# Reordered schedule for the fused conditioning and FFN kernel: loads spread over queues, conditioning built per half, last FFN steps regrouped by half, tail and residual work redistributed

A Trainium2 kernel in raw Bass, reviewed for correctness before it was run.

## The reference

~~~python
import numpy as np
import jax
import jax.numpy as jnp
def _softmax(x, axis=-1):
    return jax.nn.softmax(x, axis=axis)
def _gelu(x):
    return jax.nn.gelu(x, approximate=True)
def _silu(x):
    return jax.nn.silu(x)
def _sigmoid(x):
    return jax.nn.sigmoid(x)
def _layernorm(x, axis=-1, eps=1e-05):
    m = jnp.mean(x, axis=axis, keepdims=True)
    v = jnp.var(x, axis=axis, keepdims=True)
    return (x - m) / jnp.sqrt(v + eps)
def _scatter_add(tgt, idx, src, axis=0):
    return tgt.at[idx].add(src)
def _segment_sum(src, seg, n):
    return jax.ops.segment_sum(src, seg, n)
kernel_name = 'mk_adaln_ffn_d1_seqx_r8_cbd707'
def setup_inputs(seed: int=0):
    np.random.seed(seed)
    _w = jnp.asarray
    def _rec_inputs():
        import jax
        import jax.numpy as jnp
        _rk = jax.random.key(seed)
        x = -0.000125 + 0.9999 * jax.random.normal(jax.random.fold_in(_rk, 1), (32, 32, 256), jnp.float32)
        _lenS = 32 - jax.random.randint(jax.random.fold_in(_rk, 7), (32,), 0, max(1, 32 // 4) + 1, jnp.int32)
        _lenS2 = 32 - jax.random.randint(jax.random.fold_in(_rk, 8), (32,), 0, max(1, 32 // 4) + 1, jnp.int32)
        itok_B_0_7 = jax.random.randint(jax.random.fold_in(_rk, 11), (32,), 0, 8, jnp.int32)
        fside_8xS_0 = -0.00162727 + 0.0609077 * jax.random.normal(jax.random.fold_in(_rk, 12), (8, 32), jnp.float32)
        return (x, itok_B_0_7, fside_8xS_0)
    x, itok_B_0_7, fside_8xS_0 = _rec_inputs()
    def _L0_cond_setup():
        import jax, jax.numpy as jnp
        import numpy as np
        B, C, T = (64, 32, 256)
        D, N = (32, 8)
        key = jax.random.key(seed)
        k_x, k_s, k_w, k_b = jax.random.split(key, 4)
        scale = 1.0 / np.sqrt(C)
        x = jax.random.normal(k_x, (B, C, T), dtype=jnp.float32)
        subjects = jax.random.randint(k_s, (B,), 0, N, dtype=jnp.int64)
        weights = jax.random.normal(k_w, (N, C, D), dtype=jnp.float32) * scale
        bias = jax.random.normal(k_b, (N, D), dtype=jnp.float32) * scale
        return {'x': x, 'subjects': subjects, 'weights': weights, 'bias': bias}
    _L0_cond_all = _L0_cond_setup()
    _L0_cond_in = {k: v for k, v in _L0_cond_all.items() if k in ('weights',)}
    del _L0_cond_all
    def _L0_ffn_setup():
        import jax, jax.numpy as jnp
        import numpy as np
        B, S, H, I = (1, 64, 256, 768)
        def _quantized_matmul(x, w, scale):
            wq = w.astype(jnp.float8_e4m3fn).astype(x.dtype)
            y = jnp.einsum('bsi,io->bso', x, wq)
            return y * scale
        key = jax.random.key(seed)
        ks = jax.random.split(key, 7)
        return {'x': jax.random.normal(ks[0], (B, S, H), dtype=jnp.float32), 'gate_w': jax.random.normal(ks[1], (H, I), dtype=jnp.float32) * 0.02, 'up_w': jax.random.normal(ks[2], (H, I), dtype=jnp.float32) * 0.02, 'down_w': jax.random.normal(ks[3], (I, H), dtype=jnp.float32) * 0.02, 'gate_scale': jax.random.uniform(ks[4], (I,), dtype=jnp.float32, minval=0.5, maxval=1.5), 'up_scale': jax.random.uniform(ks[5], (I,), dtype=jnp.float32, minval=0.5, maxval=1.5), 'down_scale': jax.random.uniform(ks[6], (H,), dtype=jnp.float32, minval=0.5, maxval=1.5)}
    _L0_ffn_all = _L0_ffn_setup()
    _L0_ffn_in = {k: v for k, v in _L0_ffn_all.items() if k in ('gate_w', 'up_w', 'down_w', 'gate_scale', 'up_scale', 'down_scale')}
    del _L0_ffn_all
    return {'x': x, 'itok_B_0_7': itok_B_0_7, 'fside_8xS_0': fside_8xS_0, 'L0_cond_weights': _L0_cond_in['weights'], 'L0_ffn_gate_w': _L0_ffn_in['gate_w'], 'L0_ffn_up_w': _L0_ffn_in['up_w'], 'L0_ffn_down_w': _L0_ffn_in['down_w'], 'L0_ffn_gate_scale': _L0_ffn_in['gate_scale'], 'L0_ffn_up_scale': _L0_ffn_in['up_scale'], 'L0_ffn_down_scale': _L0_ffn_in['down_scale']}
def reference(x, itok_B_0_7, fside_8xS_0, L0_cond_weights, L0_ffn_gate_w, L0_ffn_up_w, L0_ffn_down_w, L0_ffn_gate_scale, L0_ffn_up_scale, L0_ffn_down_scale):
    import jax
    import jax.numpy as jnp
    def _L0_cond_ref(x, subjects, weights, bias):
        import jax, jax.numpy as jnp
        import numpy as np
        B, C, T = (64, 32, 256)
        D, N = (32, 8)
        w = weights[subjects]
        b = bias[subjects]
        out = jnp.einsum('bct,bcd->bdt', x, w)
        out = out + b[:, :, None]
        return out
    def _L0_ffn_ref(x, gate_w, up_w, down_w, gate_scale, up_scale, down_scale):
        import jax, jax.numpy as jnp
        import numpy as np
        B, S, H, I = (1, 64, 256, 768)
        def _quantized_matmul(x, w, scale):
            wq = w.astype(jnp.float8_e4m3fn).astype(x.dtype)
            y = jnp.einsum('bsi,io->bso', x, wq)
            return y * scale
        gate = jax.nn.silu(_quantized_matmul(x, gate_w, gate_scale))
        up = _quantized_matmul(x, up_w, up_scale)
        fuse = gate * up
        return _quantized_matmul(fuse, down_w, down_scale)
    x = x + _L0_ffn_ref(_L0_cond_ref(x, itok_B_0_7, L0_cond_weights, fside_8xS_0), L0_ffn_gate_w, L0_ffn_up_w, L0_ffn_down_w, L0_ffn_gate_scale, L0_ffn_up_scale, L0_ffn_down_scale)
    return x
_drawn_inputs = setup_inputs
def setup_inputs(seed=0):
    import zlib
    import numpy as np
    out = dict(_drawn_inputs(seed))
    spreads = {}
    factors = {'fside_8xS_0': 8.0,
     'L0_ffn_gate_scale': 5.005,
     'L0_ffn_up_scale': 5.915,
     'L0_ffn_down_scale': 5.704}
    for name, (base, spread) in spreads.items():
        noise = np.random.default_rng([zlib.crc32(name.encode()), seed]).standard_normal(out[name].shape)
        drawn = base * np.exp(spread * noise) if base else spread * noise
        out[name] = jnp.asarray(drawn.astype(out[name].dtype))
    for name, factor in factors.items():
        out[name] = (out[name] * factor).astype(out[name].dtype)
    return out
~~~

## The kernel before

This version passed the check below.

~~~python
from contextlib import ExitStack
import concourse.bass as bass
from concourse import mybir
ALU = mybir.AluOpType
ACT = mybir.ActivationFunctionType
BF16 = mybir.dt.bfloat16
F32 = mybir.dt.float32
F32R = mybir.dt.float32r
I32 = mybir.dt.int32
U32 = mybir.dt.uint32
P = 128
def adaln_ffn(
    nc: bass.Bass,
    x: bass.AP,
    subjects: bass.AP,
    bias: bass.AP,
    cond_w: bass.AP,
    gate_w: bass.AP,
    up_w: bass.AP,
    down_w: bass.AP,
    gate_scale: bass.AP,
    up_scale: bass.AP,
    down_scale: bass.AP,
    out: bass.AP,
):
    B, C, T = x.shape
    N, _, D = cond_w.shape
    HID = gate_w.shape[1]
    J = P // C
    G = B // J
    KC = T // P
    IC = HID // P
    HALVES = 2
    TOK = B * D // HALVES
    GH = G // HALVES
    GU = 2 * KC * P
    WCOL = GU + T
    STEPS = IC * HALVES
    LAG = 2
    SLOTS = 4
    LAST = 2
    WARM = 8
    LOADS = ((0, 1), (1, 2), (2, 4), (4, 6))
    assert C == D and TOK == 512 and B * C == G * P
    EXPONENT = 0x7F800000
    HALF_MORE = 0x00400000
    LEAST = 1.5 * 2.0 ** -6
    SHIFT = 2.0 ** (23 - 3)
    x_rows = x.rearrange("(g j) c t -> (j c) g t", j=J)
    out_rows = out.rearrange("(g j) c t -> (j c) g t", j=J)
    cond_rows = cond_w.rearrange("n c d -> c n d")
    gate_rows = gate_w.rearrange("(k p) i -> p k i", p=P)
    up_rows = up_w.rearrange("(k p) i -> p k i", p=P)
    down_rows = down_w.rearrange("(q p) t -> p q t", p=P)
    with ExitStack() as ctx:
        def sb(name, shape, dt=F32):
            return ctx.enter_context(nc.sbuf_tensor(name, shape, dt))
        def ps(name, shape):
            return ctx.enter_context(nc.psum_tensor(name, shape, F32))
        def sem(name):
            return ctx.enter_context(nc.semaphore(name))
        x_sb = sb("x_sb", [P, G, T])
        subj_i = sb("subj_i", [P, B], I32)
        cond_rep = sb("cond_rep", [P, N, D])
        bias_in = sb("bias_in", [N, D])
        scale_in = sb("scale_in", [2 * IC, P])
        scale_col = sb("scale_col", [P, 2 * IC])
        down_sc = sb("down_sc", [P, T])
        w_in = sb("w_in", [P, IC, WCOL])
        w_big = sb("w_big", [P, IC, WCOL])
        w_q = sb("w_q", [P, IC, WCOL], F32R)
        subj_f = sb("subj_f", [P, B])
        subj_g = sb("subj_g", [P, G])
        iota_n = sb("iota_n", [P, N])
        iota_p = sb("iota_p", [N, 1])
        big_least = sb("big_least", [P, 1])
        ident = sb("ident", [2 * IC, 2 * IC])
        warm = sb("warm", [P, TOK], BF16)
        ones_f = sb("ones_f", [2, P])
        ones_r = sb("ones_r", [2, P], F32R)
        pick = sb("pick", [P, N, G], U32)
        pick_b = sb("pick_b", [N, B])
        cond_g = sb("cond_g", [P, G, D])
        cond_bd = sb("cond_bd", [P, G, P])
        bias_b = sb("bias_b", [B, 2, D], F32R)
        bias_tok = sb("bias_tok", [2, B, D], F32R)
        h_hi = sb("h_hi", [P, HALVES, KC, TOK], F32R)
        h_lo = sb("h_lo", [P, HALVES, KC, TOK], F32R)
        silu = sb("silu", [P, 2, TOK])
        fuse = sb("fuse", [P, SLOTS, TOK])
        f_hi = sb("f_hi", [P, SLOTS, TOK], F32R)
        f_lo = sb("f_lo", [P, SLOTS, TOK], F32R)
        y_sc = sb("y_sc", [P, G, T])
        res = sb("res", [P, G, T])
        acc = ps("acc", [P, 4, 512])
        gu = ps("gu", [P, 2, 2, 512])
        warm_ps = gu[:, 0, 0]
        scale_ps = gu[:, 1, 0, 0:2 * IC]
        bias_ps = gu[0:B, 1, 1, 0:D]
        subj_in = sem("subj_in")
        cond_in = sem("cond_in")
        bias_ld = sem("bias_ld")
        scale_ld = sem("scale_ld")
        down_sc_ld = sem("down_sc_ld")
        x_ld = [sem(f"x_ld{n}") for n in range(HALVES)]
        gu_ld = [sem(f"gu_ld{i}") for i in range(len(LOADS))]
        down_ld = [sem(f"down_ld{i}") for i in range(len(LOADS))]
        warm_set = sem("warm_set")
        iota_made = sem("iota_made")
        ident_zeroed = sem("ident_zeroed")
        ident_made = sem("ident_made")
        ones_set = sem("ones_set")
        least_set = sem("least_set")
        bd_zeroed = sem("bd_zeroed")
        subj_float = sem("subj_float")
        subj_placed = sem("subj_placed")
        picks_made = sem("picks_made")
        bias_pick_made = sem("bias_pick_made")
        cond_picked = sem("cond_picked")
        cond_placed = sem("cond_placed")
        bias_picked = sem("bias_picked")
        bias_hi_made = sem("bias_hi_made")
        bias_lo_made = sem("bias_lo_made")
        bias_placed = sem("bias_placed")
        ones_made = sem("ones_made")
        scale_tp = sem("scale_tp")
        scales_made = sem("scales_made")
        h_made = sem("h_made")
        h_hi_made = sem("h_hi_made")
        h_lo_made = sem("h_lo_made")
        quant_power = sem("quant_power")
        quant_big = sem("quant_big")
        quant_sum = sem("quant_sum")
        quant_done = sem("quant_done")
        gate_made = sem("gate_made")
        up_made = sem("up_made")
        silu_made = sem("silu_made")
        fuse_made = sem("fuse_made")
        f_hi_made = sem("f_hi_made")
        f_lo_made = [sem(f"f_lo_made{n}") for n in range(HALVES)]
        f_lo_last = sem("f_lo_last")
        down_made = sem("down_made")
        y_made = sem("y_made")
        y_scaled = sem("y_scaled")
        res_made = [sem(f"res_made{n}") for n in range(2)]
        stored = sem("stored")
        block = ctx.enter_context(nc.Block())
        def gu_dst(i0, i1, part):
            return w_in[:, i0:i1, part * KC * P:(part + 1) * KC * P].rearrange("p i (k c) -> p k i c", k=KC)
        def gu_src(i0, i1, part):
            return (gate_rows, up_rows)[part][:, :, i0 * P:i1 * P].rearrange("p k (i c) -> p k i c", c=P)
        @block.sync
        def _(sp):
            sp.dma_start(subj_i[:], subjects.partition_broadcast(P)).then_inc(subj_in, 16)
            sp.dma_start(x_sb[:, 0:GH], x_rows[:, 0:GH]).then_inc(x_ld[0], 16)
            for part in range(2):
                for k in range(KC):
                    sp.dma_start(gu_dst(0, 1, part)[:, k], gu_src(0, 1, part)[:, k]).then_inc(gu_ld[0], 16)
            sp.dma_start(x_sb[:, GH:G], x_rows[:, GH:G]).then_inc(x_ld[1], 16)
            for n, (i0, i1) in enumerate(LOADS):
                if n > 0:
                    for part in range(2):
                        for k in range(KC):
                            sp.dma_start(gu_dst(i0, i1, part)[:, k], gu_src(i0, i1, part)[:, k]
                                         ).then_inc(gu_ld[n], 16)
                sp.dma_start(w_in[:, i0:i1, GU:WCOL], down_rows[:, i0:i1]).then_inc(down_ld[n], 16)
                if n == 0:
                    sp.wait_ge(bias_hi_made, 1)
                    sp.wait_ge(bias_lo_made, 1)
                    for v in range(2):
                        sp.dma_start(bias_tok[v:v + 1].bitcast(F32), bias_b[:, v].bitcast(F32)).then_inc(bias_placed, 16)
            for m0, m1 in ((0, GH), (GH, GH + 2), (GH + 2, G)):
                for n in range(2):
                    sp.wait_ge(res_made[n], m1 // 2)
                sp.dma_start(out_rows[:, m0:m1], res[:, m0:m1]).then_inc(stored, 16)
            sp.wait_ge(stored, 16 * 3)
        @block.scalar
        def _(act):
            for j in range(J):
                act.dma_start(cond_rep[j * C:(j + 1) * C], cond_rows).then_inc(cond_in, 16)
            def big(i, lo, hi, c):
                act.wait_ge(quant_power, c + 1)
                nc.scalar.activation(w_big[:, i, lo:hi], w_big[:, i, lo:hi], ACT.Relu, bias=big_least[:],
                                     scale=SHIFT).then_inc(quant_big, 1)
            act.wait_ge(bias_picked, 1)
            nc.scalar.copy(bias_b[:, 0], bias_ps).then_inc(bias_hi_made, 1)
            act.wait_ge(scale_tp, 1)
            nc.scalar.copy(scale_col[:], scale_ps).then_inc(scales_made, 1)
            act.wait_ge(least_set, 1)
            big(0, 0, GU, 0)
            act.wait_ge(cond_picked, N)
            act.wait_ge(bd_zeroed, 1)
            for j in range(0, 2):
                rows = slice(j * C, (j + 1) * C)
                nc.scalar.copy(cond_bd[rows, :, j * D:(j + 1) * D], cond_g[rows]).then_inc(cond_placed, 1)
            for n in range(HALVES):
                for k in range(KC):
                    act.wait_ge(h_made, KC * n + k + 1)
                    nc.scalar.copy(h_hi[:, n, k], acc[:, KC * n + k]).then_inc(h_hi_made, 1)
            act.wait_ge(scales_made, 1)
            big(0, GU, WCOL, 1)
            big(1, 0, WCOL, 2)
            def silu_of(s):
                act.wait_ge(gate_made, s + 1)
                if s >= 2:
                    act.wait_ge(fuse_made, s - 1)
                nc.scalar.activation(silu[:, s % 2], gu[:, s % 2, 0], ACT.Silu,
                                     scale=scale_col[:, s // 2:s // 2 + 1]).then_inc(silu_made, 1)
            def round_of(s, cols, count):
                act.wait_ge(fuse_made, count)
                if s >= SLOTS:
                    act.wait_ge(down_made, s - SLOTS + 1)
                nc.scalar.copy(f_hi[:, s % SLOTS, cols], fuse[:, s % SLOTS, cols]).then_inc(f_hi_made, 1)
            for s in range(STEPS):
                silu_of(s)
                if s >= 1:
                    round_of(s - 1, slice(0, TOK), s)
                if s % 2 == 0 and s // 2 + 2 < IC:
                    big(s // 2 + 2, 0, WCOL, s // 2 + 3)
            for q in range(LAST):
                round_of(STEPS - 1, slice(q * TOK // LAST, (q + 1) * TOK // LAST), STEPS + q)
        @block.gpsimd
        def _(pool):
            pool.dma_start(bias_in[:], bias).then_inc(bias_ld, 16)
            pool.dma_start(scale_in[0:IC], gate_scale.rearrange("(q p) -> q p", p=P)).then_inc(scale_ld, 16)
            pool.dma_start(scale_in[IC:2 * IC], up_scale.rearrange("(q p) -> q p", p=P)).then_inc(scale_ld, 16)
            nc.gpsimd.memset(warm[:], 0.0).then_inc(warm_set, 1)
            pool.wait_ge(warm_set, 1)
            nc.gpsimd.iota(iota_n[:], [[1, N]], base=0, channel_multiplier=0,
                           allow_small_or_imprecise_dtypes=True).then_inc(iota_made, 1)
            pool.wait_ge(iota_made, 1)
            nc.gpsimd.iota(iota_p[:], [[0, 1]], base=0, channel_multiplier=1,
                           allow_small_or_imprecise_dtypes=True).then_inc(iota_made, 1)
            pool.wait_ge(iota_made, 2)
            nc.gpsimd.memset(ones_f[:], 1.0).then_inc(ones_set, 1)
            pool.wait_ge(ones_set, 1)
            nc.gpsimd.memset(ident[:], 0.0).then_inc(ident_zeroed, 1)
            pool.wait_ge(ident_zeroed, 1)
            nc.gpsimd.affine_select(out=ident[:], in_=ident[:], compare_op=ALU.not_equal, fill=1.0, base=0,
                                    pattern=[[-1, 2 * IC]], channel_multiplier=1).then_inc(ident_made, 1)
            pool.wait_ge(ident_made, 1)
            nc.gpsimd.memset(big_least[:], -LEAST * SHIFT).then_inc(least_set, 1)
            nc.gpsimd.memset(cond_bd[:], 0.0).then_inc(bd_zeroed, 1)
            pool.dma_start(down_sc[:], down_scale.partition_broadcast(P)).then_inc(down_sc_ld, 16)
            for s in range(1, STEPS - 1, 2):
                pool.wait_ge(f_hi_made, s + 1)
                if s >= SLOTS:
                    pool.wait_ge(down_made, s - SLOTS + 1)
                nc.gpsimd.tensor_tensor(f_lo[:, s % SLOTS], fuse[:, s % SLOTS],
                                        f_hi[:, s % SLOTS].bitcast(F32),
                                        ALU.subtract).then_inc(f_lo_made[1], 1)
            for m in range(1, G, 2):
                pool.wait_ge(x_ld[m // GH], 16)
                pool.wait_ge(y_scaled, m + 1)
                nc.gpsimd.tensor_tensor(res[:, m], y_sc[:, m], x_sb[:, m], ALU.add).then_inc(res_made[1], 1)
        @block.vector
        def _(dve):
            def power(i, lo, hi, n_gu, n_down):
                n = [n for n, (i0, i1) in enumerate(LOADS) if i0 <= i < i1][0]
                if n_gu:
                    dve.wait_ge(gu_ld[n], 16 * 2 * KC)
                if n_down:
                    dve.wait_ge(down_ld[n], 16)
                nc.vector.tensor_scalar(w_big[:, i, lo:hi].bitcast(U32), w_in[:, i, lo:hi].bitcast(U32), EXPONENT,
                                        HALF_MORE, ALU.bitwise_and, ALU.bitwise_or).then_inc(quant_power, 1)
            def add_big(i, lo, hi, c):
                dve.wait_ge(quant_big, c + 1)
                nc.vector.scalar_tensor_tensor(w_in[:, i, lo:hi], w_big[:, i, lo:hi], LEAST * SHIFT,
                                               w_in[:, i, lo:hi], ALU.add, ALU.add).then_inc(quant_sum, 1)
            def take_big(i, lo, hi, c):
                dve.wait_ge(quant_sum, c + 1)
                nc.vector.scalar_tensor_tensor(w_q[:, i, lo:hi], w_in[:, i, lo:hi], LEAST * SHIFT,
                                               w_big[:, i, lo:hi], ALU.subtract, ALU.subtract
                                               ).then_inc(quant_done, 1)
            dve.wait_ge(subj_in, 16)
            nc.vector.tensor_copy(subj_f[:], subj_i[:]).then_inc(subj_float, 1)
            dve.wait_ge(ones_set, 1)
            nc.vector.tensor_copy(ones_r[:], ones_f[:]).then_inc(ones_made, 1)
            dve.wait_ge(subj_float, 1)
            dve.wait_ge(iota_made, 2)
            nc.vector.tensor_tensor(pick_b[:], subj_f[0:N], iota_p[:].to_broadcast([N, B]),
                                    ALU.is_equal).then_inc(bias_pick_made, 1)
            for j in range(J):
                rows = slice(j * C, (j + 1) * C)
                nc.vector.tensor_copy(subj_g[rows], subj_f[rows].rearrange("p (g j) -> p g j", j=J)[:, :, j]
                                      ).then_inc(subj_placed, 1)
            dve.wait_ge(subj_placed, J)
            nc.vector.tensor_tensor(pick[:], subj_g[:].unsqueeze(1).to_broadcast([P, N, G]),
                                    iota_n[:].unsqueeze(2).to_broadcast([P, N, G]),
                                    ALU.is_equal).then_inc(picks_made, 1)
            dve.wait_ge(bias_hi_made, 1)
            nc.vector.tensor_tensor(bias_b[:, 1], bias_ps, bias_b[:, 0].bitcast(F32),
                                    ALU.subtract).then_inc(bias_lo_made, 1)
            dve.wait_ge(picks_made, 1)
            dve.wait_ge(cond_in, 16 * J)
            for n in range(N):
                data = cond_rep[:, n].unsqueeze(1).to_broadcast([P, G, D])
                if n == 0:
                    nc.vector.tensor_copy(cond_g[:], data).then_inc(cond_picked, 1)
                else:
                    dve.wait_ge(cond_picked, n)
                    nc.vector.copy_predicated(cond_g[:], pick[:, n].unsqueeze(2).to_broadcast([P, G, D]),
                                              data).then_inc(cond_picked, 1)
                if n == N - 2:
                    power(0, 0, GU, 1, 0)
            dve.wait_ge(bd_zeroed, 1)
            dve.wait_ge(cond_picked, N)
            for j in range(2, J):
                rows = slice(j * C, (j + 1) * C)
                nc.vector.tensor_copy(cond_bd[rows, :, j * D:(j + 1) * D], cond_g[rows]).then_inc(cond_placed, 1)
            add_big(0, 0, GU, 0)
            power(0, GU, WCOL, 0, 1)
            take_big(0, 0, GU, 0)
            power(1, 0, WCOL, 1, 1)
            for n in range(HALVES):
                for k in range(KC):
                    dve.wait_ge(h_hi_made, KC * n + k + 1)
                    nc.vector.tensor_tensor(h_lo[:, n, k], acc[:, KC * n + k], h_hi[:, n, k].bitcast(F32),
                                            ALU.subtract).then_inc(h_lo_made, 1)
            add_big(0, GU, WCOL, 1)
            add_big(1, 0, WCOL, 2)
            take_big(0, GU, WCOL, 1)
            take_big(1, 0, WCOL, 2)
            power(2, 0, WCOL, 1, 1)
            def fuse_of(s, cols):
                dve.wait_ge(up_made, s + 1)
                dve.wait_ge(silu_made, s + 1)
                if s >= SLOTS:
                    dve.wait_ge(f_lo_made[s % 2], (s - SLOTS) // 2 + 1)
                nc.vector.scalar_tensor_tensor(
                    fuse[:, s % SLOTS, cols], gu[:, s % 2, 1, cols], scale_col[:, IC + s // 2:IC + s // 2 + 1],
                    silu[:, s % 2, cols], ALU.mult, ALU.mult).then_inc(fuse_made, 1)
            def rest_of(s, cols, count):
                dve.wait_ge(f_hi_made, count)
                if s >= SLOTS:
                    dve.wait_ge(down_made, s - SLOTS + 1)
                nc.vector.tensor_tensor(f_lo[:, s % SLOTS, cols], fuse[:, s % SLOTS, cols],
                                        f_hi[:, s % SLOTS, cols].bitcast(F32),
                                        ALU.subtract).then_inc(f_lo_last if s == STEPS - 1 else f_lo_made[0], 1)
            dve.wait_ge(scales_made, 1)
            whole = slice(0, TOK)
            for s in range(STEPS - 1):
                i = s // 2 + 2
                fuse_of(s, whole)
                if i < IC:
                    if s % 2 == 0:
                        add_big(i, 0, WCOL, i + 1)
                        if i + 1 < IC:
                            power(i + 1, 0, WCOL, 1, 1)
                    else:
                        take_big(i, 0, WCOL, i + 1)
                if s % 2 == 1:
                    rest_of(s - 1, whole, s)
            pieces = [slice(q * TOK // LAST, (q + 1) * TOK // LAST) for q in range(LAST)]
            fuse_of(STEPS - 1, pieces[0])
            rest_of(STEPS - 2, whole, STEPS - 1)
            for q in range(1, LAST):
                fuse_of(STEPS - 1, pieces[q])
            for q in range(LAST):
                rest_of(STEPS - 1, pieces[q], STEPS + q)
            dve.wait_ge(down_sc_ld, 16)
            for n in range(HALVES):
                dve.wait_ge(x_ld[n], 16)
            for m in range(G):
                if m < GH:
                    dve.wait_ge(down_made, STEPS - 1)
                else:
                    dve.wait_ge(y_made, (m - GH) // 2 * 2 + 2)
                nc.vector.tensor_tensor(y_sc[:, m], acc[:, m // 2, (m % 2) * T:(m % 2 + 1) * T], down_sc[:],
                                        ALU.mult).then_inc(y_scaled, 1)
                if m % 2 == 1:
                    dve.wait_ge(y_scaled, m)
                    nc.vector.tensor_tensor(res[:, m - 1], y_sc[:, m - 1], x_sb[:, m - 1],
                                            ALU.add).then_inc(res_made[0], 1)
        @block.tensor
        def _(pe):
            pe.wait_ge(warm_set, 1)
            for _ in range(WARM):
                nc.tensor.matmul(warm_ps, warm[:, 0:P], warm[:], start=True, stop=True)
            pe.wait_ge(bias_pick_made, 1)
            pe.wait_ge(bias_ld, 16)
            nc.tensor.matmul(bias_ps, pick_b[:], bias_in[:], start=True, stop=True).then_inc(bias_picked, 1)
            pe.wait_ge(ident_made, 1)
            pe.wait_ge(scale_ld, 32)
            nc.tensor.matmul(scale_ps, scale_in[:], ident[:], start=True, stop=True).then_inc(scale_tp, 1)
            for _ in range(WARM):
                nc.tensor.matmul(warm_ps, warm[:, 0:P], warm[:], start=True, stop=True)
            pe.wait_ge(cond_placed, J)
            for n in range(HALVES):
                pe.wait_ge(x_ld[n], 16)
                for k in range(KC):
                    bank = acc[:, KC * n + k]
                    for g in range(GH):
                        nc.tensor.matmul(bank[:, g * P:(g + 1) * P], x_sb[:, n * GH + g, k * P:(k + 1) * P],
                                         cond_bd[:, n * GH + g], start=(g == 0), stop=False,
                                         skip_group_check=True)
                    if n == 0 and k == 0:
                        pe.wait_ge(ones_made, 1)
                        pe.wait_ge(bias_placed, 32)
                    nc.tensor.matmul(bank, ones_r[:], bias_tok[:, n * TOK // D:(n + 1) * TOK // D], start=False,
                                     stop=True, skip_group_check=True).then_inc(h_made, 1)
            def gate_up(s):
                i, n = divmod(s, 2)
                if s >= 2:
                    pe.wait_ge(silu_made, s - 1)
                pe.wait_ge(quant_done, i + 2 if i else 1)
                for part, made in ((0, gate_made), (1, up_made)):
                    if part == 1 and s >= 2:
                        pe.wait_ge(fuse_made, s - 1)
                    if s == 1 and part == 0:
                        pe.wait_ge(scales_made, 1)
                    if s == 1 and part == 1:
                        pe.wait_ge(bias_lo_made, 1)
                    for v, (h, h_sem) in enumerate(((h_hi, h_hi_made), (h_lo, h_lo_made))):
                        for k in range(KC):
                            if s < 2 and part == 0:
                                pe.wait_ge(h_sem, KC * n + k + 1)
                            col = (part * KC + k) * P
                            last = nc.tensor.matmul(gu[:, s % 2, part], w_q[:, i, col:col + P], h[:, n, k],
                                                    start=(v == 0 and k == 0), stop=(v == 1 and k == KC - 1))
                    last.then_inc(made, 1)
            def down_tile(s, v, m):
                i, n = divmod(s, 2)
                tile = n * GH + m
                return nc.tensor.matmul(acc[:, tile // 2, (tile % 2) * T:(tile % 2 + 1) * T],
                                        (f_hi, f_lo)[v][:, s % SLOTS, m * P:(m + 1) * P], w_q[:, i, GU:WCOL],
                                        start=(i == 0 and v == 0 and tile % 2 == 0),
                                        stop=(i == IC - 1 and v == 1), skip_group_check=True)
            def down(s):
                i, n = divmod(s, 2)
                pe.wait_ge(quant_done, i + 2)
                if s < 2:
                    pe.wait_ge(h_lo_made, KC * (n + 1))
                pe.wait_ge(f_hi_made, s + 1)
                for m in range(GH):
                    down_tile(s, 0, m)
                pe.wait_ge(f_lo_made[n], s // 2 + 1)
                for m in range(GH):
                    last = down_tile(s, 1, m)
                last.then_inc(down_made, 1)
            for s in range(STEPS):
                gate_up(s)
                if s >= LAG:
                    down(s - LAG)
            down(STEPS - 2)
            for q in range(LAST):
                pe.wait_ge(f_hi_made, STEPS + q)
                for m in range(q * GH // LAST, (q + 1) * GH // LAST):
                    down_tile(STEPS - 1, 0, m)
                pe.wait_ge(f_lo_last, q + 1)
                for m in range(q * GH // LAST, (q + 1) * GH // LAST):
                    down_tile(STEPS - 1, 1, m).then_inc(y_made, 1)
_INS = ["x", "itok_B_0_7", "fside_8xS_0", "L0_cond_weights", "L0_ffn_gate_w", "L0_ffn_up_w", "L0_ffn_down_w",
        "L0_ffn_gate_scale", "L0_ffn_up_scale", "L0_ffn_down_scale"]
def kernel(**inputs):
    import numpy as _np
    import concourse.bacc as _bacc
    from concourse import mybir as _mybir
    from concourse.bass_utils import run_bass_kernel_spmd as _run
    nc = _bacc.Bacc("TRN2", target_bir_lowering=False, num_devices=1)
    arrays, args = {}, []
    for name in _INS:
        a = _np.ascontiguousarray(inputs[name])
        arrays[f"in_{name}_dram"] = a
        args.append(nc.dram_tensor(f"in_{name}_dram", a.shape, _mybir.dt.from_np(a.dtype), kind="ExternalInput").ap())
    shape = arrays["in_x_dram"].shape
    args.append(nc.dram_tensor("out_0_dram", shape, _mybir.dt.float32, kind="ExternalOutput").ap())
    adaln_ffn(nc, *args)
    r = _run(nc, [arrays], core_ids=[0])
    return r.results[0]["out_0_dram"]
~~~

## The change

The change shortens the start and the end of the kernel. Conditioning weights are picked and placed one token half at a time, loads are split per weight chunk and over the SP and ACT queues, and quantisation work fills gaps between the `h_lo` subtractions. The last four steps run as (4,0), (5,0), (4,1), (5,1), so that half 0 finishes early and its scaling, residual add and store overlap with the last matmuls of half 1. Residual adds are shared by VectorE and GpSimd, and the last output tiles are stored from two queues.

~~~diff
--- before.py
+++ after.py
@@ -38,10 +38,13 @@
     STEPS = IC * HALVES
     LAG = 2
     SLOTS = 4
     LAST = 2
-    WARM = 8
-    LOADS = ((0, 1), (1, 2), (2, 4), (4, 6))
+    WARM = (14, 10)
+    DOWN_LOADS = ((0, 1), (1, 2), (2, IC))
+    STEP = [(i, n) for i in range(IC - 2) for n in range(HALVES)] + [(IC - 2, 0), (IC - 1, 0), (IC - 2, 1),
+                                                                     (IC - 1, 1)]
+    HALF_DONE = [max(s for s, (_, m) in enumerate(STEP) if m == n) for n in range(HALVES)]
     assert C == D and TOK == 512 and B * C == G * P
     EXPONENT = 0x7F800000
     HALF_MORE = 0x00400000
     LEAST = 1.5 * 2.0 ** -6
@@ -102,10 +105,10 @@
         bias_ld = sem("bias_ld")
         scale_ld = sem("scale_ld")
         down_sc_ld = sem("down_sc_ld")
         x_ld = [sem(f"x_ld{n}") for n in range(HALVES)]
-        gu_ld = [sem(f"gu_ld{i}") for i in range(len(LOADS))]
-        down_ld = [sem(f"down_ld{i}") for i in range(len(LOADS))]
+        gu_ld = [sem(f"gu_ld{i}") for i in range(IC)]
+        down_ld = [sem(f"down_ld{i}") for i in range(len(DOWN_LOADS))]
         warm_set = sem("warm_set")
         iota_made = sem("iota_made")
         ident_zeroed = sem("ident_zeroed")
         ident_made = sem("ident_made")
@@ -115,10 +118,10 @@
         subj_float = sem("subj_float")
         subj_placed = sem("subj_placed")
         picks_made = sem("picks_made")
         bias_pick_made = sem("bias_pick_made")
-        cond_picked = sem("cond_picked")
-        cond_placed = sem("cond_placed")
+        cond_picked = [sem(f"cond_picked{n}") for n in range(HALVES)]
+        cond_placed = [sem(f"cond_placed{n}") for n in range(HALVES)]
         bias_picked = sem("bias_picked")
         bias_hi_made = sem("bias_hi_made")
         bias_lo_made = sem("bias_lo_made")
         bias_placed = sem("bias_placed")
@@ -136,64 +139,82 @@
         up_made = sem("up_made")
         silu_made = sem("silu_made")
         fuse_made = sem("fuse_made")
         f_hi_made = sem("f_hi_made")
-        f_lo_made = [sem(f"f_lo_made{n}") for n in range(HALVES)]
+        f_lo_dve = sem("f_lo_dve")
+        f_lo_pool = sem("f_lo_pool")
         f_lo_last = sem("f_lo_last")
         down_made = sem("down_made")
         y_made = sem("y_made")
         y_scaled = sem("y_scaled")
-        res_made = [sem(f"res_made{n}") for n in range(2)]
+        res_dve = sem("res_dve")
+        res_pool = sem("res_pool")
         stored = sem("stored")
         block = ctx.enter_context(nc.Block())
-        def gu_dst(i0, i1, part):
-            return w_in[:, i0:i1, part * KC * P:(part + 1) * KC * P].rearrange("p i (k c) -> p k i c", k=KC)
-        def gu_src(i0, i1, part):
-            return (gate_rows, up_rows)[part][:, :, i0 * P:i1 * P].rearrange("p k (i c) -> p k i c", c=P)
+        def lo_wait(eng, s):
+            eng.wait_ge((f_lo_dve, f_lo_pool)[s % 2], s // 2 + 1)
         @block.sync
         def _(sp):
             sp.dma_start(subj_i[:], subjects.partition_broadcast(P)).then_inc(subj_in, 16)
+            for j in range(2, J):
+                sp.dma_start(cond_rep[j * C:(j + 1) * C], cond_rows).then_inc(cond_in, 16)
             sp.dma_start(x_sb[:, 0:GH], x_rows[:, 0:GH]).then_inc(x_ld[0], 16)
-            for part in range(2):
-                for k in range(KC):
-                    sp.dma_start(gu_dst(0, 1, part)[:, k], gu_src(0, 1, part)[:, k]).then_inc(gu_ld[0], 16)
+            def load_gu(i):
+                for part, rows in ((0, gate_rows), (1, up_rows)):
+                    dst = w_in[:, i, part * KC * P:(part + 1) * KC * P].rearrange("p (k c) -> p k c", k=KC)
+                    sp.dma_start(dst, rows[:, :, i * P:(i + 1) * P]).then_inc(gu_ld[i], 16)
+            def load_down(q):
+                i0, i1 = DOWN_LOADS[q]
+                sp.dma_start(w_in[:, i0:i1, GU:WCOL], down_rows[:, i0:i1]).then_inc(down_ld[q], 16)
+            load_gu(0)
             sp.dma_start(x_sb[:, GH:G], x_rows[:, GH:G]).then_inc(x_ld[1], 16)
-            for n, (i0, i1) in enumerate(LOADS):
-                if n > 0:
-                    for part in range(2):
-                        for k in range(KC):
-                            sp.dma_start(gu_dst(i0, i1, part)[:, k], gu_src(i0, i1, part)[:, k]
-                                         ).then_inc(gu_ld[n], 16)
-                sp.dma_start(w_in[:, i0:i1, GU:WCOL], down_rows[:, i0:i1]).then_inc(down_ld[n], 16)
-                if n == 0:
-                    sp.wait_ge(bias_hi_made, 1)
-                    sp.wait_ge(bias_lo_made, 1)
-                    for v in range(2):
-                        sp.dma_start(bias_tok[v:v + 1].bitcast(F32), bias_b[:, v].bitcast(F32)).then_inc(bias_placed, 16)
-            for m0, m1 in ((0, GH), (GH, GH + 2), (GH + 2, G)):
-                for n in range(2):
-                    sp.wait_ge(res_made[n], m1 // 2)
-                sp.dma_start(out_rows[:, m0:m1], res[:, m0:m1]).then_inc(stored, 16)
-            sp.wait_ge(stored, 16 * 3)
+            load_down(0)
+            load_gu(1)
+            load_down(1)
+            load_gu(2)
+            load_down(2)
+            for i in range(3, IC):
+                load_gu(i)
+            sp.wait_ge(res_dve, GH // 2)
+            sp.wait_ge(res_pool, GH // 2)
+            sp.dma_start(out_rows[:, 0:GH], res[:, 0:GH]).then_inc(stored, 16)
+            sp.wait_ge(res_dve, GH // 2 + 1)
+            sp.wait_ge(res_pool, GH // 2 + 1)
+            sp.dma_start(out_rows[:, GH:GH + 2], res[:, GH:GH + 2]).then_inc(stored, 16)
+            sp.wait_ge(res_pool, GH // 2 + 2)
+            sp.dma_start(out_rows[:, G - 2], res[:, G - 2]).then_inc(stored, 16)
+            sp.wait_ge(stored, 16 * 4)
         @block.scalar
         def _(act):
-            for j in range(J):
+            for j in range(0, 2):
                 act.dma_start(cond_rep[j * C:(j + 1) * C], cond_rows).then_inc(cond_in, 16)
+            act.dma_start(bias_in[:], bias).then_inc(bias_ld, 16)
+            nc.scalar.preload_act_table(ACT.Silu)
             def big(i, lo, hi, c):
                 act.wait_ge(quant_power, c + 1)
                 nc.scalar.activation(w_big[:, i, lo:hi], w_big[:, i, lo:hi], ACT.Relu, bias=big_least[:],
                                      scale=SHIFT).then_inc(quant_big, 1)
             act.wait_ge(bias_picked, 1)
             nc.scalar.copy(bias_b[:, 0], bias_ps).then_inc(bias_hi_made, 1)
+            act.wait_ge(bias_hi_made, 1)
+            act.dma_start(bias_tok[0:1].bitcast(F32), bias_b[:, 0].bitcast(F32)).then_inc(bias_placed, 16)
+            act.wait_ge(bias_lo_made, 1)
+            act.dma_start(bias_tok[1:2].bitcast(F32), bias_b[:, 1].bitcast(F32)).then_inc(bias_placed, 16)
+            act.dma_start(down_sc[:], down_scale.partition_broadcast(P)).then_inc(down_sc_ld, 16)
+            def place(n):
+                groups = slice(n * GH, (n + 1) * GH)
+                act.wait_ge(cond_picked[n], N)
+                for j in range(0, 2):
+                    rows = slice(j * C, (j + 1) * C)
+                    nc.scalar.copy(cond_bd[rows, groups, j * D:(j + 1) * D],
+                                   cond_g[rows, groups]).then_inc(cond_placed[n], 1)
+            act.wait_ge(bd_zeroed, 1)
+            place(0)
             act.wait_ge(scale_tp, 1)
             nc.scalar.copy(scale_col[:], scale_ps).then_inc(scales_made, 1)
             act.wait_ge(least_set, 1)
             big(0, 0, GU, 0)
-            act.wait_ge(cond_picked, N)
-            act.wait_ge(bd_zeroed, 1)
-            for j in range(0, 2):
-                rows = slice(j * C, (j + 1) * C)
-                nc.scalar.copy(cond_bd[rows, :, j * D:(j + 1) * D], cond_g[rows]).then_inc(cond_placed, 1)
+            place(1)
             for n in range(HALVES):
                 for k in range(KC):
                     act.wait_ge(h_made, KC * n + k + 1)
                     nc.scalar.copy(h_hi[:, n, k], acc[:, KC * n + k]).then_inc(h_hi_made, 1)
@@ -203,10 +224,11 @@
             def silu_of(s):
                 act.wait_ge(gate_made, s + 1)
                 if s >= 2:
                     act.wait_ge(fuse_made, s - 1)
+                i = STEP[s][0]
                 nc.scalar.activation(silu[:, s % 2], gu[:, s % 2, 0], ACT.Silu,
-                                     scale=scale_col[:, s // 2:s // 2 + 1]).then_inc(silu_made, 1)
+                                     scale=scale_col[:, i:i + 1]).then_inc(silu_made, 1)
             def round_of(s, cols, count):
                 act.wait_ge(fuse_made, count)
                 if s >= SLOTS:
                     act.wait_ge(down_made, s - SLOTS + 1)
@@ -218,50 +240,45 @@
                 if s % 2 == 0 and s // 2 + 2 < IC:
                     big(s // 2 + 2, 0, WCOL, s // 2 + 3)
             for q in range(LAST):
                 round_of(STEPS - 1, slice(q * TOK // LAST, (q + 1) * TOK // LAST), STEPS + q)
+            act.wait_ge(res_dve, G // 2)
+            act.dma_start(out_rows[:, G - 1], res[:, G - 1]).then_inc(stored, 16)
         @block.gpsimd
         def _(pool):
-            pool.dma_start(bias_in[:], bias).then_inc(bias_ld, 16)
-            pool.dma_start(scale_in[0:IC], gate_scale.rearrange("(q p) -> q p", p=P)).then_inc(scale_ld, 16)
-            pool.dma_start(scale_in[IC:2 * IC], up_scale.rearrange("(q p) -> q p", p=P)).then_inc(scale_ld, 16)
-            nc.gpsimd.memset(warm[:], 0.0).then_inc(warm_set, 1)
-            pool.wait_ge(warm_set, 1)
             nc.gpsimd.iota(iota_n[:], [[1, N]], base=0, channel_multiplier=0,
                            allow_small_or_imprecise_dtypes=True).then_inc(iota_made, 1)
             pool.wait_ge(iota_made, 1)
             nc.gpsimd.iota(iota_p[:], [[0, 1]], base=0, channel_multiplier=1,
                            allow_small_or_imprecise_dtypes=True).then_inc(iota_made, 1)
             pool.wait_ge(iota_made, 2)
-            nc.gpsimd.memset(ones_f[:], 1.0).then_inc(ones_set, 1)
-            pool.wait_ge(ones_set, 1)
             nc.gpsimd.memset(ident[:], 0.0).then_inc(ident_zeroed, 1)
             pool.wait_ge(ident_zeroed, 1)
             nc.gpsimd.affine_select(out=ident[:], in_=ident[:], compare_op=ALU.not_equal, fill=1.0, base=0,
                                     pattern=[[-1, 2 * IC]], channel_multiplier=1).then_inc(ident_made, 1)
             pool.wait_ge(ident_made, 1)
+            pool.dma_start(scale_in[0:IC], gate_scale.rearrange("(q p) -> q p", p=P)).then_inc(scale_ld, 16)
+            pool.dma_start(scale_in[IC:2 * IC], up_scale.rearrange("(q p) -> q p", p=P)).then_inc(scale_ld, 16)
+            nc.gpsimd.memset(cond_bd[:], 0.0).then_inc(bd_zeroed, 1)
             nc.gpsimd.memset(big_least[:], -LEAST * SHIFT).then_inc(least_set, 1)
-            nc.gpsimd.memset(cond_bd[:], 0.0).then_inc(bd_zeroed, 1)
-            pool.dma_start(down_sc[:], down_scale.partition_broadcast(P)).then_inc(down_sc_ld, 16)
             for s in range(1, STEPS - 1, 2):
                 pool.wait_ge(f_hi_made, s + 1)
                 if s >= SLOTS:
                     pool.wait_ge(down_made, s - SLOTS + 1)
                 nc.gpsimd.tensor_tensor(f_lo[:, s % SLOTS], fuse[:, s % SLOTS],
                                         f_hi[:, s % SLOTS].bitcast(F32),
-                                        ALU.subtract).then_inc(f_lo_made[1], 1)
-            for m in range(1, G, 2):
+                                        ALU.subtract).then_inc(f_lo_pool, 1)
+            for m in range(0, G, 2):
                 pool.wait_ge(x_ld[m // GH], 16)
                 pool.wait_ge(y_scaled, m + 1)
-                nc.gpsimd.tensor_tensor(res[:, m], y_sc[:, m], x_sb[:, m], ALU.add).then_inc(res_made[1], 1)
+                nc.gpsimd.tensor_tensor(res[:, m], y_sc[:, m], x_sb[:, m], ALU.add).then_inc(res_pool, 1)
         @block.vector
         def _(dve):
-            def power(i, lo, hi, n_gu, n_down):
-                n = [n for n, (i0, i1) in enumerate(LOADS) if i0 <= i < i1][0]
-                if n_gu:
-                    dve.wait_ge(gu_ld[n], 16 * 2 * KC)
-                if n_down:
-                    dve.wait_ge(down_ld[n], 16)
+            def power(i, lo, hi):
+                if lo == 0:
+                    dve.wait_ge(gu_ld[i], 32)
+                if hi > GU:
+                    dve.wait_ge(down_ld[min(i, len(DOWN_LOADS) - 1)], 16)
                 nc.vector.tensor_scalar(w_big[:, i, lo:hi].bitcast(U32), w_in[:, i, lo:hi].bitcast(U32), EXPONENT,
                                         HALF_MORE, ALU.bitwise_and, ALU.bitwise_or).then_inc(quant_power, 1)
             def add_big(i, lo, hi, c):
                 dve.wait_ge(quant_big, c + 1)
@@ -271,12 +288,14 @@
                 dve.wait_ge(quant_sum, c + 1)
                 nc.vector.scalar_tensor_tensor(w_q[:, i, lo:hi], w_in[:, i, lo:hi], LEAST * SHIFT,
                                                w_big[:, i, lo:hi], ALU.subtract, ALU.subtract
                                                ).then_inc(quant_done, 1)
+            nc.vector.memset(warm[:].bitcast(U32), 0).then_inc(warm_set, 1)
+            nc.vector.memset(ones_f[:], 1.0).then_inc(ones_set, 1)
+            dve.wait_ge(ones_set, 1)
+            nc.vector.tensor_copy(ones_r[:], ones_f[:]).then_inc(ones_made, 1)
             dve.wait_ge(subj_in, 16)
             nc.vector.tensor_copy(subj_f[:], subj_i[:]).then_inc(subj_float, 1)
-            dve.wait_ge(ones_set, 1)
-            nc.vector.tensor_copy(ones_r[:], ones_f[:]).then_inc(ones_made, 1)
             dve.wait_ge(subj_float, 1)
             dve.wait_ge(iota_made, 2)
             nc.vector.tensor_tensor(pick_b[:], subj_f[0:N], iota_p[:].to_broadcast([N, B]),
                                     ALU.is_equal).then_inc(bias_pick_made, 1)
@@ -287,57 +306,70 @@
             dve.wait_ge(subj_placed, J)
             nc.vector.tensor_tensor(pick[:], subj_g[:].unsqueeze(1).to_broadcast([P, N, G]),
                                     iota_n[:].unsqueeze(2).to_broadcast([P, N, G]),
                                     ALU.is_equal).then_inc(picks_made, 1)
-            dve.wait_ge(bias_hi_made, 1)
-            nc.vector.tensor_tensor(bias_b[:, 1], bias_ps, bias_b[:, 0].bitcast(F32),
-                                    ALU.subtract).then_inc(bias_lo_made, 1)
+            def pick_cond(h, n):
+                groups = slice(h * GH, (h + 1) * GH)
+                data = cond_rep[:, n].unsqueeze(1).to_broadcast([P, GH, D])
+                if n == 0:
+                    nc.vector.tensor_copy(cond_g[:, groups], data).then_inc(cond_picked[h], 1)
+                else:
+                    dve.wait_ge(cond_picked[h], n)
+                    nc.vector.copy_predicated(cond_g[:, groups],
+                                              pick[:, n, groups].unsqueeze(2).to_broadcast([P, GH, D]),
+                                              data).then_inc(cond_picked[h], 1)
+            def place(h):
+                groups = slice(h * GH, (h + 1) * GH)
+                dve.wait_ge(cond_picked[h], N)
+                for j in range(2, J):
+                    rows = slice(j * C, (j + 1) * C)
+                    nc.vector.tensor_copy(cond_bd[rows, groups, j * D:(j + 1) * D],
+                                          cond_g[rows, groups]).then_inc(cond_placed[h], 1)
             dve.wait_ge(picks_made, 1)
             dve.wait_ge(cond_in, 16 * J)
             for n in range(N):
-                data = cond_rep[:, n].unsqueeze(1).to_broadcast([P, G, D])
-                if n == 0:
-                    nc.vector.tensor_copy(cond_g[:], data).then_inc(cond_picked, 1)
-                else:
-                    dve.wait_ge(cond_picked, n)
-                    nc.vector.copy_predicated(cond_g[:], pick[:, n].unsqueeze(2).to_broadcast([P, G, D]),
-                                              data).then_inc(cond_picked, 1)
-                if n == N - 2:
-                    power(0, 0, GU, 1, 0)
+                pick_cond(0, n)
+                if n == N // 2:
+                    dve.wait_ge(bias_hi_made, 1)
+                    nc.vector.tensor_tensor(bias_b[:, 1], bias_ps, bias_b[:, 0].bitcast(F32),
+                                            ALU.subtract).then_inc(bias_lo_made, 1)
             dve.wait_ge(bd_zeroed, 1)
-            dve.wait_ge(cond_picked, N)
-            for j in range(2, J):
-                rows = slice(j * C, (j + 1) * C)
-                nc.vector.tensor_copy(cond_bd[rows, :, j * D:(j + 1) * D], cond_g[rows]).then_inc(cond_placed, 1)
-            add_big(0, 0, GU, 0)
-            power(0, GU, WCOL, 0, 1)
-            take_big(0, 0, GU, 0)
-            power(1, 0, WCOL, 1, 1)
+            place(0)
+            power(0, 0, GU)
+            for n in range(N):
+                pick_cond(1, n)
+                if n == N // 2 - 1:
+                    add_big(0, 0, GU, 0)
+                if n == N // 2 + 1:
+                    take_big(0, 0, GU, 0)
+            place(1)
+            between = [lambda: power(0, GU, WCOL), lambda: power(1, 0, WCOL), lambda: add_big(0, GU, WCOL, 1),
+                       lambda: take_big(0, GU, WCOL, 1)]
             for n in range(HALVES):
                 for k in range(KC):
                     dve.wait_ge(h_hi_made, KC * n + k + 1)
                     nc.vector.tensor_tensor(h_lo[:, n, k], acc[:, KC * n + k], h_hi[:, n, k].bitcast(F32),
                                             ALU.subtract).then_inc(h_lo_made, 1)
-            add_big(0, GU, WCOL, 1)
+                    between[KC * n + k]()
             add_big(1, 0, WCOL, 2)
-            take_big(0, GU, WCOL, 1)
             take_big(1, 0, WCOL, 2)
-            power(2, 0, WCOL, 1, 1)
+            power(2, 0, WCOL)
             def fuse_of(s, cols):
                 dve.wait_ge(up_made, s + 1)
                 dve.wait_ge(silu_made, s + 1)
                 if s >= SLOTS:
-                    dve.wait_ge(f_lo_made[s % 2], (s - SLOTS) // 2 + 1)
+                    lo_wait(dve, s - SLOTS)
+                i = STEP[s][0]
                 nc.vector.scalar_tensor_tensor(
-                    fuse[:, s % SLOTS, cols], gu[:, s % 2, 1, cols], scale_col[:, IC + s // 2:IC + s // 2 + 1],
+                    fuse[:, s % SLOTS, cols], gu[:, s % 2, 1, cols], scale_col[:, IC + i:IC + i + 1],
                     silu[:, s % 2, cols], ALU.mult, ALU.mult).then_inc(fuse_made, 1)
             def rest_of(s, cols, count):
                 dve.wait_ge(f_hi_made, count)
                 if s >= SLOTS:
                     dve.wait_ge(down_made, s - SLOTS + 1)
                 nc.vector.tensor_tensor(f_lo[:, s % SLOTS, cols], fuse[:, s % SLOTS, cols],
                                         f_hi[:, s % SLOTS, cols].bitcast(F32),
-                                        ALU.subtract).then_inc(f_lo_last if s == STEPS - 1 else f_lo_made[0], 1)
+                                        ALU.subtract).then_inc(f_lo_last if s == STEPS - 1 else f_lo_dve, 1)
             dve.wait_ge(scales_made, 1)
             whole = slice(0, TOK)
             for s in range(STEPS - 1):
                 i = s // 2 + 2
@@ -345,49 +377,51 @@
                 if i < IC:
                     if s % 2 == 0:
                         add_big(i, 0, WCOL, i + 1)
                         if i + 1 < IC:
-                            power(i + 1, 0, WCOL, 1, 1)
+                            power(i + 1, 0, WCOL)
                     else:
                         take_big(i, 0, WCOL, i + 1)
                 if s % 2 == 1:
                     rest_of(s - 1, whole, s)
             pieces = [slice(q * TOK // LAST, (q + 1) * TOK // LAST) for q in range(LAST)]
+            def scale_y(m):
+                nc.vector.tensor_tensor(y_sc[:, m], acc[:, m // 2, (m % 2) * T:(m % 2 + 1) * T], down_sc[:],
+                                        ALU.mult).then_inc(y_scaled, 1)
+            def add_x(m):
+                dve.wait_ge(y_scaled, m + 1)
+                nc.vector.tensor_tensor(res[:, m], y_sc[:, m], x_sb[:, m], ALU.add).then_inc(res_dve, 1)
             fuse_of(STEPS - 1, pieces[0])
-            rest_of(STEPS - 2, whole, STEPS - 1)
             for q in range(1, LAST):
                 fuse_of(STEPS - 1, pieces[q])
             for q in range(LAST):
                 rest_of(STEPS - 1, pieces[q], STEPS + q)
             dve.wait_ge(down_sc_ld, 16)
             for n in range(HALVES):
                 dve.wait_ge(x_ld[n], 16)
-            for m in range(G):
+            for m in range(0, G, 2):
                 if m < GH:
-                    dve.wait_ge(down_made, STEPS - 1)
+                    dve.wait_ge(down_made, HALF_DONE[0] + 1)
                 else:
-                    dve.wait_ge(y_made, (m - GH) // 2 * 2 + 2)
-                nc.vector.tensor_tensor(y_sc[:, m], acc[:, m // 2, (m % 2) * T:(m % 2 + 1) * T], down_sc[:],
-                                        ALU.mult).then_inc(y_scaled, 1)
-                if m % 2 == 1:
-                    dve.wait_ge(y_scaled, m)
-                    nc.vector.tensor_tensor(res[:, m - 1], y_sc[:, m - 1], x_sb[:, m - 1],
-                                            ALU.add).then_inc(res_made[0], 1)
+                    dve.wait_ge(y_made, m - GH + 2)
+                scale_y(m)
+                scale_y(m + 1)
+                add_x(m + 1)
         @block.tensor
         def _(pe):
             pe.wait_ge(warm_set, 1)
-            for _ in range(WARM):
+            for _ in range(WARM[0]):
                 nc.tensor.matmul(warm_ps, warm[:, 0:P], warm[:], start=True, stop=True)
             pe.wait_ge(bias_pick_made, 1)
             pe.wait_ge(bias_ld, 16)
             nc.tensor.matmul(bias_ps, pick_b[:], bias_in[:], start=True, stop=True).then_inc(bias_picked, 1)
             pe.wait_ge(ident_made, 1)
             pe.wait_ge(scale_ld, 32)
             nc.tensor.matmul(scale_ps, scale_in[:], ident[:], start=True, stop=True).then_inc(scale_tp, 1)
-            for _ in range(WARM):
+            for _ in range(WARM[1]):
                 nc.tensor.matmul(warm_ps, warm[:, 0:P], warm[:], start=True, stop=True)
-            pe.wait_ge(cond_placed, J)
             for n in range(HALVES):
+                pe.wait_ge(cond_placed[n], J)
                 pe.wait_ge(x_ld[n], 16)
                 for k in range(KC):
                     bank = acc[:, KC * n + k]
                     for g in range(GH):
@@ -399,9 +433,9 @@
                         pe.wait_ge(bias_placed, 32)
                     nc.tensor.matmul(bank, ones_r[:], bias_tok[:, n * TOK // D:(n + 1) * TOK // D], start=False,
                                      stop=True, skip_group_check=True).then_inc(h_made, 1)
             def gate_up(s):
-                i, n = divmod(s, 2)
+                i, n = STEP[s]
                 if s >= 2:
                     pe.wait_ge(silu_made, s - 1)
                 pe.wait_ge(quant_done, i + 2 if i else 1)
                 for part, made in ((0, gate_made), (1, up_made)):
@@ -419,23 +453,23 @@
                             last = nc.tensor.matmul(gu[:, s % 2, part], w_q[:, i, col:col + P], h[:, n, k],
                                                     start=(v == 0 and k == 0), stop=(v == 1 and k == KC - 1))
                     last.then_inc(made, 1)
             def down_tile(s, v, m):
-                i, n = divmod(s, 2)
+                i, n = STEP[s]
                 tile = n * GH + m
                 return nc.tensor.matmul(acc[:, tile // 2, (tile % 2) * T:(tile % 2 + 1) * T],
                                         (f_hi, f_lo)[v][:, s % SLOTS, m * P:(m + 1) * P], w_q[:, i, GU:WCOL],
                                         start=(i == 0 and v == 0 and tile % 2 == 0),
                                         stop=(i == IC - 1 and v == 1), skip_group_check=True)
             def down(s):
-                i, n = divmod(s, 2)
+                i, n = STEP[s]
                 pe.wait_ge(quant_done, i + 2)
                 if s < 2:
                     pe.wait_ge(h_lo_made, KC * (n + 1))
                 pe.wait_ge(f_hi_made, s + 1)
                 for m in range(GH):
                     down_tile(s, 0, m)
-                pe.wait_ge(f_lo_made[n], s // 2 + 1)
+                lo_wait(pe, s)
                 for m in range(GH):
                     last = down_tile(s, 1, m)
                 last.then_inc(down_made, 1)
             for s in range(STEPS):
~~~

## The check

The check is the build for the chip, then a run in the instruction-level simulator with its race detector on. The run must end, and the outputs must be finite and agree with the reference within bounds. The ways it can end:

A. it passes
B. a data race: two accesses to the same memory (SBUF, PSUM or DRAM) that nothing orders, a PSUM bank conflict among them
C. a semaphore race: a wait that different increments can meet, or an increment or clear that is not ordered with a wait and can change what the wait sees
D. deadlock or hang: instructions wait on each other for ever, whether the build finds the cycle, the simulator stops, or the run times out
E. NaN or inf turns up in an output or on the way
F. wrong values: finite, but they differ from the reference by more than the check allows
G. a read of memory that was never written or still holds another tile's data, or an access out of bounds
H. the build refuses the kernel: no space, an operand or instruction that the hardware rules do not allow, or a check of the builder such as low-precision accumulation
I. the chip stops the program with an error

## The review, before the run

Sizes: G=8, GH=4, KC=2, IC=6, STEPS=12, SLOTS=4, LAST=2. `STEP` ends with s=8 (4,0), s=9 (5,0), s=10 (4,1), s=11 (5,1), and `HALF_DONE` is [9, 11].

**Least trusted: `f_lo` for the late steps.** PE consumes `f_lo` in `down(s)` behind `lo_wait(pe, s)`, which is `(f_lo_dve, f_lo_pool)[s % 2] >= s // 2 + 1`.
- Pool produces odd steps with `for s in range(1, STEPS - 1, 2)`: s=1,3,5,7,9, so `f_lo_pool` reaches 5. `down(9)` needs 5, which is met.
- VectorE produces even steps inside `for s in range(STEPS - 1)` with `if s % 2 == 1: rest_of(s - 1, whole, s)`. Trips s=1,3,5,7,9 give rests 0,2,4,6,8, so `f_lo_dve` reaches 5.
- Step 10 was covered by `rest_of(STEPS - 2, whole, STEPS - 1)` after the loop. The change deletes that line and nothing replaces it. The remaining `rest_of(STEPS - 1, ...)` calls increment `f_lo_last`.
- `down(STEPS - 2)` runs `lo_wait(pe, 10)`, which is `f_lo_dve >= 6`. Only five increments exist in the program.

PE therefore issues the four `f_hi` tiles of step 10 and then waits for ever. `y_made` stays at 0. VectorE passes `HALF_DONE[0] + 1` = 10, because `down(0)` to `down(9)` complete, and finishes m=0 and m=2. It then stops at m=4 on `y_made >= 2`. Pool stops on `y_scaled >= 5`, SP on `res_dve >= 3`, and ACT on `res_dve >= 4`. The half-0 store goes out; nothing after it does.

**Whether something fails earlier:**
- Quantisation counters: the order is (0,gu), (0,down), 1, 2, 3, 4, 5 for power, big, add and take. `gate_up` needs `i + 2 if i else 1`, and `take_big(5)` at DVE s=7 gives 7. ACT reaches `big(0, GU, ...)` only after all four `h_hi` copies. PE's four `h` banks need nothing from VectorE's `between` work, so there is no cycle.
- Loads: `gu_ld[i]` gets two DMAs and is waited at 32. `down_ld[min(i, 2)]` matches `DOWN_LOADS`. `cond_in` is fed from two queues but waited only at its total of 64; `bias_placed` likewise at 32.
- Conditioning halves: `cond_picked[h]` reaches 8 and `cond_placed[h]` reaches 2+2=4=J. ACT reads `cond_g` half 0 while VectorE picks half 1; the columns are disjoint. Both engines wait `bd_zeroed` before placing.
- Bias: `bias_hi_made` orders ACT's read of `bias_ps` before VectorE's read. Each `bias_tok` DMA waits for its own row.
- PSUM scratch: warm-up, scale and bias use three different banks of `gu`. Step 1 waits `scales_made` and `bias_lo_made` before overwriting.
- Slot reuse: `fuse_of(11)` waits `lo_wait(dve, 7)`, that is `f_lo_pool >= 4`, met. `fuse_of(10)` waits `f_lo_dve >= 4`, met. `f_hi` and `f_lo` rewrites wait `down_made`.
- Early drain: half 0 reads `acc` banks 0 and 1 after `down(9)`. Steps 10 and 11 write only banks 2 and 3, so no bank conflict arises.
- Accumulation: `start` falls on i=0 with even tiles, `stop` on i=5. The new order keeps (0,n) first in each half. Scale columns follow `STEP[s][0]` in both `silu_of` and `fuse_of`.
- Residual and stores: even m goes to Pool and odd m to VectorE, four each, and the counts match the waits. The four stores match `16 * 4`. These would close if PE ran on.
- Build: `preload_act_table` and the `bitcast(U32)` memset are the only new forms. The second covers 512 bf16 as 256 whole words. Neither looks refusable.

No read of stale `f_lo` slot 2 (still step 6's data) can occur, since the wait in front of it never passes. The result is a stall rather than wrong values.

Chances: A 2%, B 2%, C 1%, D 91%, E 0.5%, F 1%, G 0.5%, H 1.5%, I 0.5%.
Forecast: D

## The result

The version deadlocked.

~~~text
DeadlockException: Deadlock detected!
simulate(): machine quiescent with 36 timeline(s) still parked — deadlock:
  core 0 I-197: parked on SemWait { wait: SyncWait { sync_type: semaphore, id: 156, ant_name: Some("res_dve"), wait_mode: sem_ge_imm, wait_value: Some(4), wait_reg: None }, receive_overhead_ns: 4 }
  core 0 I-235: parked on SemWait { wait: SyncWait { sync_type: semaphore, id: 155, ant_name: Some("y_scaled"), wait_mode: sem_ge_imm, wait_value: Some(5), wait_reg: None }, receive_overhead_ns: 35 }
  core 0 I-237: parked on DeviceAcquire { device: Engine { engine: Pool, component: WAIT_STAGE }, role: OTHER, parts: DeviceParts { mask: 65535, mode: 0 } }
  core 0 I-434: parked on SemWait { wait: SyncWait { sync_type: semaphore, id: 154, ant_name: Some("y_made"), wait_mode: sem_ge_imm, wait_value: Some(2), wait_reg: None }, receive_overhead_ns: 7 }
  core 0 I-435: parked on DeviceAcquire { device: Engine { engine: DVE, component: WAIT_STAGE }, role: OTHER, parts: DeviceParts { mask: 65535, mode: 0 } }
  core 0 I-437: parked on DeviceAcquire { device: Engine { engine: DVE, component: WAIT_STAGE }, role: OTHER, parts: DeviceParts { mask: 65535, mode: 0 } }
  core 0 I-439: parked on DeviceAcquire { device: Engine { engine: DVE, component: WAIT_STAGE }, role: OTHER, parts: DeviceParts { mask: 65535, mode: 0 } }
  core 0 I-440: parked on DeviceAcquire { device: Engine { engine: DVE, component: WAIT_STAGE }, role: OTHER, parts: DeviceParts { mask: 65535, mode: 0 } }
  core 0 I-442: parked on DeviceAcquire { device: Engine { engine: DVE, component: WAIT_STAGE }, role: OTHER, parts: DeviceParts { mask: 65535, mode: 0 } }
  core 0 I-759: parked on DeviceAcquire { device: Engine { engine: PE, component: WAIT_STAGE }, role: OTHER, parts: DeviceParts { mask: 65535, mode: 0 } }
  core 0 I-759: parked on SemWait { wait: SyncWait { sync_type: semaphore, id: 150, ant_name: Some("f_lo_dve"), wait_mode: sem_ge_imm, wait_value: Some(6), wait_reg: None }, receive_overhead_ns: 29 }
  core 0 I-760: parked on DeviceAcquire { device: Engine { engine: PE, component: WAIT_STAGE }, role: OTHER, parts: DeviceParts { mask: 65535, mode: 0 } }
  core 0 I-761: parked on DeviceAcquire { device: Engine { engine: PE, component: WAIT_STAGE }, role: OTHER, parts: DeviceParts { mask: 65535, mode: 0 } }
  core 0 I-762: parked on DeviceAcquire { device: Engine { engine: PE, component: WAIT_STAGE }, role: OTHER, parts: DeviceParts { mask: 65535, mode: 0 } }
[cut]
~~~

## The repair

A later version passed the same check. Against the failing version:

~~~diff
--- before.py
+++ after.py
@@ -391,6 +391,7 @@
                 dve.wait_ge(y_scaled, m + 1)
                 nc.vector.tensor_tensor(res[:, m], y_sc[:, m], x_sb[:, m], ALU.add).then_inc(res_dve, 1)
             fuse_of(STEPS - 1, pieces[0])
+            rest_of(STEPS - 2, whole, STEPS - 1)
             for q in range(1, LAST):
                 fuse_of(STEPS - 1, pieces[q])
             for q in range(LAST):
~~~

## Why

**The fault.** The change removed one call on VectorE and left its consumer on TensorE. In the version before, `rest_of(STEPS - 2, whole, STEPS - 1)` stood after `fuse_of(STEPS - 1, pieces[0])`. It wrote the `f_lo` tile of step 10 and incremented the even-step semaphore. After the change that line is gone and no other code does either job for step 10.

**Counting the producer.** The only increments of `f_lo_dve` come from `rest_of`, through `.then_inc(f_lo_last if s == STEPS - 1 else f_lo_dve, 1)`. With STEPS = 12 the loop `for s in range(STEPS - 1)` runs s = 0 to 10. The guard `if s % 2 == 1: rest_of(s - 1, whole, s)` fires at s = 1, 3, 5, 7, 9, so steps 0, 2, 4, 6, 8 are covered and `f_lo_dve` stops at 5. The last trip, s = 10, is even, which is why step 10 always needed its own call. The two calls for step 11 increment `f_lo_last` instead.

**Counting the waiter.** `down(s)` calls `lo_wait(pe, s)`, which waits on `(f_lo_dve, f_lo_pool)[s % 2], s // 2 + 1`. For `down(STEPS - 2)`, s = 10, that is `f_lo_dve >= 6`. No other wait on `f_lo_dve` asks for 6: the largest in `fuse_of` is 4, at s = 10. The parked wait on `f_lo_dve` with `wait_value: Some(6)` is therefore this one.

**Code order.** On TensorE the wait stands after the four `f_hi` tiles of step 10 and before all of the step-11 down matmuls. On VectorE nothing that would raise the semaphore is still ahead; its queue simply moves on. This is a wait on an increment that does not exist, not a cycle. The other engines stall behind it:
- The step-11 `f_lo` tiles carry `.then_inc(y_made, 1)` and never run. VectorE finishes m = 0 and m = 2, since `down_made` reaches 10, then parks at m = 4 on `y_made >= 2`.
- By then `y_scaled` is 4, so Pool parks at m = 4 on `y_scaled >= 5`.
- `res_dve` is 2, so ACT parks on `act.wait_ge(res_dve, G // 2)`, that is 4.

These three waits all appear in the message; the counts reached are worked out from the code. By the code SP waits on `res_dve >= 3` after its first store; that entry is not among the printed lines, which are cut.

**The repair.** Its single line puts `rest_of(STEPS - 2, whole, STEPS - 1)` back between the two pieces of `fuse_of` for step 11. It waits `f_hi_made >= 11`, which ACT supplies with `round_of(10, ...)` in its trip s = 11, and `down_made >= 7`. It then writes slot 2 of `f_lo` and raises `f_lo_dve` to 6.

This cures the fault, because the missing data is produced as well as the missing increment. Lowering the wait to 5 would only have removed the stall: TensorE could then have read slot 2 with the remainder of step 6 still in it (not run).

The regrouped `STEP` order, the split loads, the per-half conditioning and the four stores stand unchanged in the version that passed, so the deadlock does not lie in them. What the evidence does not settle is whether another position for the call would also pass; that was not run.

## On a chip

Yes: TensorE would wait for ever on a semaphore that nothing raises to 6, and the other engines would stop behind it, so the run would not end. This rests on the counts in the code and on the Trainium skill's "Debugging Trainium Hangs", which lists unsatisfiable semaphore waits as a cause of kernel hangs; no chip run is shown.

## The review in hindsight

The review was right in letter and cause. The step that decided it was to list the trips of VectorE's loop that reach `rest_of` (s = 1, 3, 5, 7, 9, giving steps 0, 2, 4, 6, 8), and to set the total of 5 against `f_lo_dve >= 6` in `down(STEPS - 2)`. It also noticed that the diff deletes `rest_of(STEPS - 2, whole, STEPS - 1)` with no replacement.

It then followed the stall outwards. The predicted waits on `y_made >= 2`, `y_scaled >= 5` and `res_dve >= 4` are all in the tool's message. The predicted SP wait on `res_dve >= 3` does not appear in the printed part, so it stays unconfirmed there. The doubtful places it closed, such as the new step order and the early drain of `acc`, are consistent with the one-line repair passing.

## What to carry to other kernels

When a change moves the tail of a software pipeline, total the increments of each semaphore over all loop trips and peeled calls, and compare that with the largest value any engine waits for. Steps handled outside the loop are easy to lose, because the loop alone still looks complete. When a count falls short, look for the missing producer before touching the wait: lowering the number could let the consumer through without its data. In a long list of parked instructions, look first for the wait whose semaphore has no increment left in the program; the others may only be queued behind it.
